# A change to a kernel

A Trainium2 kernel in raw Bass. Each change is traced through the code before it is run; then its result is given, and at the end why.

## The inputs

The reference program's inputs, by name, type and shape:

~~~text
x: float32 [64, 128, 128]
ctx_1024: float32 [64, 77, 128]
fside_BxSxS2_0: float32 [64, 128, 77]
mask_BxSxS2_ff0: float32 [64, 128, 77]
L0_attn_w_qkv: float32 [384, 128]
L0_attn_w_swiglu: float32 [256, 128]
L0_attn_w_out: float32 [128, 128]
L0_xattn_Wq: float32 [128, 128]
L0_xattn_bq: float32 [128]
L0_xattn_Wk: float32 [128, 128]
L0_xattn_bk: float32 [128]
L0_xattn_Wv: float32 [128, 128]
L0_xattn_bv: float32 [128]
L0_xattn_Wo: float32 [128, 128]
L0_xattn_bo: float32 [128]
L0_ffn_router_w: float32 [8, 128]
L0_ffn_expert_bias: float32 [8]
L0_ffn_w1: float32 [8, 256, 128]
L0_ffn_w3: float32 [8, 256, 128]
L0_ffn_w2: float32 [8, 128, 256]
L0_ffn_sw1: float32 [2, 256, 128]
L0_ffn_sw3: float32 [2, 256, 128]
L0_ffn_sw2: float32 [2, 128, 256]
L1_attn_W_in: float32 [128, 512]
L1_attn_b_in: float32 [512]
L1_attn_conv_w: float32 [256, 1, 4]
L1_attn_conv_b: float32 [256]
L1_attn_x_proj_w: float32 [256, 48]
L1_attn_dt_proj_w: float32 [16, 256]
L1_attn_dt_bias: float32 [256]
L1_attn_A_log: float32 [256, 16]
L1_attn_D_param: float32 [256]
L1_attn_W_out: float32 [256, 128]
L1_attn_b_out: float32 [128]
L1_xattn_Wq: float32 [128, 1024]
L1_xattn_bq: float32 [1024]
L1_xattn_Wk: float32 [128, 1024]
L1_xattn_bk: float32 [1024]
L1_xattn_Wv: float32 [128, 1024]
L1_xattn_bv: float32 [1024]
L1_xattn_Wo: float32 [1024, 128]
L1_xattn_bo: float32 [128]
L1_xattn_ln_gamma: float32 [128]
L1_xattn_ln_beta: float32 [128]
L1_ffn_w_gate: float32 [512, 128]
L1_ffn_w_up: float32 [512, 128]
L1_ffn_w_down: float32 [128, 512]
~~~

## The kernel

This version passes the check below. Parts that the changes do not touch are left out, as marked.

~~~python
from contextlib import ExitStack
import numpy as np
import concourse.bass as bass
from concourse import mybir
F32 = mybir.dt.float32
BF16 = mybir.dt.bfloat16
U32 = mybir.dt.uint32
ALU = mybir.AluOpType
ACT = mybir.ActivationFunctionType
AX = mybir.AxisListType
ds = bass.ds
B, T, D = 64, 128, 128
S2 = 77
GB = 4
NG = B // GB
GT = GB * T
ROW = D + 2
REGION = B * T
ET = 256
# ... lines 20 to 29 left out
        self.sem = sem
        self.per_pass = per_pass
    def at(self, done, k):
        return done * self.per_pass + k
def behind(i, n):
    return not isinstance(i, int) or i >= n
def clear_spent(core, sp):
    for signal in core.spent:
        sp.sem_clear(signal.sem)
class Core:
    to_whole = 1.5 * 2.0 ** 23
    def __init__(self, nc, ctx, ins, out):
        self.nc, self.ctx, self.ins, self.out = nc, ctx, ins, out
        self.spent, self.spent_ctx = [], ExitStack()
        self.own, self.own_ctx = [], ExitStack()
    def sb(self, name, shape, dt=F32):
        return self.ctx.enter_context(self.nc.sbuf_tensor(name, shape, dt))
# ... lines 47 to 49 left out
        self.own, self.own_ctx = [], ExitStack()
    def lasting(self, name, per_pass):
        return Signal(self.ctx.enter_context(self.nc.semaphore(name)), per_pass)
    def sig(self, name, per_pass=1):
        self.own.append(Signal(self.own_ctx.enter_context(self.nc.semaphore(name)), per_pass))
        return self.own[-1]
def setup(core):
    nc = core.nc
    with nc.Block() as block:
# ... lines 59 to 70 left out
        def _(pool):
# ... lines 72 to 74 left out
            nc.gpsimd.memset(core.minus_half[:, :], -0.5)
            nc.gpsimd.memset(core.euler[:, :], float(np.e))
            nc.gpsimd.memset(core.ln_eps[:, :], LN_EPS)
# ... lines 78 to 90 stand in the diff
    mean_odd, spread_odd = core.stats[:, :, 4], core.stats[:, :, 5]
    nc.vector.tensor_tensor(gap[:, :], mean_even, mean_odd, ALU.subtract)
    nc.vector.tensor_tensor(core.rstd[:, :], spread_even, spread_odd, ALU.add).then_inc(folded, 1)
    nc.vector.tensor_tensor(core.mean[:, :], mean_even, mean_odd, ALU.add)
    dve.wait_ge(folded, 8 * done + 1)
    nc.vector.scalar_tensor_tensor(gap[:, :], gap[:, :], half_n / 2.0, gap[:, :],
                                   ALU.mult, ALU.mult).then_inc(folded, 1)
    dve.wait_ge(folded, 8 * done + 2)
    nc.vector.tensor_tensor(core.rstd[:, :], core.rstd[:, :], gap[:, :], ALU.add).then_inc(folded, 1)
    dve.wait_ge(folded, 8 * done + 3)
    nc.vector.tensor_scalar(core.rstd[:, :], core.rstd[:, :], 1.0 / D, LN_EPS,
                            ALU.mult, ALU.add).then_inc(folded, 1)
    nc.vector.tensor_scalar(core.mean[:, :], core.mean[:, :], 0.5, None, ALU.mult)
    dve.wait_ge(core.rooted, done + 1)
    nc.vector.reciprocal(root[:, :], root[:, :]).then_inc(folded, 1)
    dve.wait_ge(folded, 8 * done + 5)
    nc.vector.tensor_tensor(turn[:, :], core.rstd[:, :], root[:, :], ALU.mult).then_inc(folded, 1)
    dve.wait_ge(folded, 8 * done + 6)
    nc.vector.scalar_tensor_tensor(turn[:, :], turn[:, :], -0.5, root[:, :],
                                   ALU.mult, ALU.mult).then_inc(folded, 1)
    dve.wait_ge(folded, 8 * done + 7)
    nc.vector.scalar_tensor_tensor(core.rstd[:, :], turn[:, :], 1.5, root[:, :],
                                   ALU.add, ALU.mult).then_inc(folded, 1)
def phase_aft(core):
    nc = core.nc
    x = core.x
    with ExitStack() as ctx:
        def sb(name, shape, dt=F32):
            return ctx.enter_context(nc.sbuf_tensor(name, shape, dt))
        def ps(name, shape, dt=F32):
            return ctx.enter_context(nc.psum_tensor(name, shape, dt))
        core.next_signals()
        def sig(name, per_pass=1):
            return core.sig(name, per_pass)
# ... lines 125 to 153 left out
        x_normed = sig("a_x_normed")
        x_turned = sig("a_x_turned")
# ... lines 156 to 180 left out
        measured = sig("a_measured")
        def on(g):
            return 0 <= g < NG
# ... lines 184 to 186 left out
        block = ctx.enter_context(nc.Block())
# ... lines 188 to 478 left out
        def sb(name, shape, dt=F32):
            return ctx.enter_context(nc.sbuf_tensor(name, shape, dt))
        def ps(name, shape, dt=F32):
            return ctx.enter_context(nc.psum_tensor(name, shape, dt))
        core.next_signals()
        def sig(name, per_pass=1):
            return core.sig(name, per_pass)
        shift = sb("b_shift", [128, B])
# ... lines 487 to 510 left out
        x_normed = sig("b_x_normed")
        bo_added = sig("b_bo_added")
        x_turned = sig("b_x_turned")
        xT_ready = sig("b_xT_ready")
# ... lines 515 to 521 left out
        lowered = sig("b_lowered")
# ... lines 523 to 526 left out
        pT_ready = sig("b_pT_ready", per)
# ... lines 528 to 530 left out
        x_steps = sig("b_x_steps", 2)
        def on(i, k):
            return not isinstance(i, int) or 0 <= i + k < B
# ... lines 534 to 536 left out
        block = ctx.enter_context(nc.Block())
# ... lines 538 to 781 left out
        core.y_dram = nc.dram_tensor("m_y_scratch", [2 * B * T, D], F32, kind="Internal").ap()
        core.tabled = core.lasting("tabled", 1)
        core.rows_scattered = [core.lasting(f"m_scattered{n}", 128) for n in range(5)]
        core.y_scattered = [core.lasting(f"e_scattered{n}", 32) for n in range(8)]
# ... lines 786 to 793 left out
        def sb(name, shape, dt=F32):
            return ctx.enter_context(nc.sbuf_tensor(name, shape, dt))
        def ps(name, shape, dt=F32):
            return ctx.enter_context(nc.psum_tensor(name, shape, dt))
        core.next_signals()
        def sig(name, per_pass=1):
            return core.sig(name, per_pass)
        ones = sb("m_ones", [128, 128])
        which = sb("m_which", [128, top_k, GB * routed])
        shift = sb("m_shift", [128, B])
# ... lines 804 to 820 left out
        index = sb("m_index", [128, slots, top_k * GB], U32)
# ... lines 822 to 841 left out
        shifted = sig("m_shifted", 2)
        x_normed = sig("m_x_normed")
        x_doubled = sig("m_x_doubled")
        ids_set = sig("m_ids_set")
        x_turned = sig("m_x_turned")
        xT_ready = sig("m_xT_ready")
# ... lines 848 to 859 left out
        core.shared_left = left
# ... lines 861 to 1148 left out
def run_experts(core, table, y_dram, block):
# ... lines 1150 to 1152 left out
    with ExitStack() as ctx:
        def sb(name, shape, dt=F32):
            return ctx.enter_context(nc.sbuf_tensor(name, shape, dt))
        def ps(name, shape, dt=F32):
            return ctx.enter_context(nc.psum_tensor(name, shape, dt))
        core.next_signals()
        def sig(name, per_pass=1):
            return core.sig(name, per_pass)
# ... lines 1161 to 1166 left out
        index = sb("e_index", [128, y_slots, lots], U32)
# ... lines 1168 to 1173 left out
        x_turned = sig("e_x_turned")
        xT_ready = sig("e_xT_ready")
# ... lines 1176 to 1346 left out
def phase_scan(core, block):
# ... lines 1348 to 1364 left out
    with ExitStack() as ctx:
        def sb(name, shape, dt=F32):
            return ctx.enter_context(nc.sbuf_tensor(name, shape, dt))
        def ps(name, shape, dt=F32):
            return ctx.enter_context(nc.psum_tensor(name, shape, dt))
        core.next_signals()
        def sig(name, per_pass=1):
            return core.sig(name, per_pass)
        tap_w = core.w["s_taps"]
        shift = sb("s_shift", [128, B])
# ... lines 1375 to 1394 left out
        f_ps = ps("s_f_ps", [128, 2, GT])
# ... lines 1396 to 1401 left out
        measured = sig("s_measured")
# ... lines 1403 to 1418 left out
        cleared = sig("s_cleared", 2)
        x_normed = sig("s_x_normed")
        bo_added = sig("s_bo_added")
        x_turned = sig("s_x_turned")
        xT_ready = sig("s_xT_ready")
# ... lines 1424 to 1445 left out
        summed = sig("s_summed", len(inline))
        y_ready = sig("s_y_ready")
        o_ready = sig("s_o_ready")
        x_steps = sig("s_x_steps")
# ... lines 1450 to 1455 left out
        lots = -(-B * S2 // 128)
        parts = 16 * 128 // 512
        lot_slots, stages = 3, 3
        lotT = sb("s_lotT", [128, lot_slots, 128])
        stage = sb("s_stage", [128, stages, 512])
        core.vp_dram = nc.dram_tensor("c_vp_scratch", [B * S2, 16 * 128], F32, kind="Internal").ap()
        lot_in = [sig(f"s_lot_in{n}", 16) for n in range(lot_slots)]
        core.lot_out = [sig(f"s_lot_out{n}", 16) for n in range(stages)]
        lot_made = sig("s_lot_made")
        lot_taken = sig("s_lot_taken")
        def slots_of(g):
            if g < NG - 2:
# ... lines 1468 to 1994 left out
        def _(pe):
# ... lines 1996 to 2189 left out
            project_res(1, 1, 0)
# ... lines 2191 to 2197 stand in the diff
    per = heads // banks
# ... lines 2199 to 2201 left out
    begin, ahead_x, ahead_turn, ahead_k, ahead_v = 7, 5, 4, 7, 2
# ... lines 2203 to 2209 stand in the diff
        def sig(name, per_pass=1):
            return core.sig(name, per_pass)
# ... lines 2212 to 2223 left out
        inner_stats = sb("c_inner_stats", [128, 6])
# ... lines 2225 to 2231 stand in the diff
        vp_dram, lot_out = core.vp_dram, core.lot_out
        units = -(-B * S2 // 128) * heads * 128 // 512
        s_ps = ps("c_s_ps", [128, banks, 512])
        turn_ps = ps("c_turn_ps", [128, 2, 512])
        f_ps = ps("c_f_ps", [128, 2, 512])
# ... lines 2237 to 2244 left out
        x_normed = sig("c_x_normed")
        kept = sig("c_kept")
        front_ready = sig("c_front_ready")
        front_taken = sig("c_front_taken")
        scored = sig("c_scored")
        top_ready = sig("c_top_ready")
        lowered = sig("c_lowered")
# ... lines 2252 to 2255 left out
        pT_ready = sig("c_pT_ready", 3)
        y_ready = sig("c_y_ready")
        inner_steps = sig("c_inner_steps", 4)
        inner_eps = sig("c_inner_eps")
        inner_rstd = sig("c_inner_rstd")
        scaled = sig("c_scaled", 2)
        summed = sig("c_summed")
        measured = sig("c_measured")
# ... lines 2264 to 2269 stand in the diff
            for i in range(-begin, B + 2):
# ... lines 2271 to 2277 left out
        front = 0
        for i in range(-begin, B + 2):
# ... lines 2280 to 2284 left out
            for kind, what in here:
# ... lines 2286 to 2292 stand in the diff
                if g >= 2:
                    done = key_no[((g - 2) * GB + GB - 1, 3)]
                    sp.wait_ge(front_ready.sem, front_ready.at(done, 1))
# ... lines 2296 to 2299 left out
            def load_values(i):
                stored = min(units, (((i + 1) * S2 - 1) // 128 + 1) * heads * 128 // 512)
                for n, out in enumerate(lot_out):
                    sp.wait_ge(out.sem, out.at(-(-(stored - n) // len(lot_out)), 0))
# ... lines 2304 to 2307 left out
                whole = 128 * (lumps - 1)
                own = vp_dram[i * S2:(i + 1) * S2, :].rearrange("s (h d) -> (s h) d", d=128)
                sp.dma_start(vp[:, i % vp_slots, 0:lumps - 1, :],
                             own[0:whole, :].rearrange("(c p) d -> p c d", p=128)).then_inc(slot.sem, 16)
                sp.dma_start(vp[0:last_lump, i % vp_slots, lumps - 1, :], own[whole:rows, :]).then_inc(slot.sem, 16)
            def step(i):
                if (i + ahead_k + 3) % GB == 0 and on(i + ahead_k + 3):
                    load_group((i + ahead_k + 3) // GB)
                if on(i + ahead_v):
                    load_values(i + ahead_v)
            load_group(0)
            for name in WEIGHTS["q"]:
                sp.dma_start(core.w[name][:], core.ins[name]).then_inc(core.landed["q"].sem, 16)
# ... lines 2321 to 2327 stand in the diff
                pool.wait_ge(x_normed.sem, x_normed.at(i, 1))
                nc.gpsimd.tensor_tensor(x[:, i, :], xs[:, i % 2, :], core.w["c_bo"][:, :],
                                        ALU.add).then_inc(kept.sem, 1)
            def inner_root(i):
                pool.wait_ge(inner_steps.sem, inner_steps.at(i, 3))
                variance = inner_mv[:, i % 2, 1:2]
                nc.gpsimd.tensor_tensor(variance, variance, core.ln_eps[:, :], ALU.add).then_inc(inner_eps.sem, 1)
                pool.wait_ge(inner_eps.sem, inner_eps.at(i, 1))
                nc.gpsimd.tensor_tensor(variance, variance, core.minus_half[:, 0:1],
                                        ALU.pow).then_inc(inner_rstd.sem, 1)
            def gamma_beta(i):
                pool.wait_ge(inner_steps.sem, inner_steps.at(i, 1))
# ... lines 2340 to 2353 left out
            def first_root(g):
                own = slice(g * GB, (g + 1) * GB)
                pool.wait_ge(first_steps.sem, first_steps.at(g, 2))
                variance = first_mv[:, own, 1]
                nc.gpsimd.tensor_tensor(variance, variance, core.ln_eps[:, :].broadcast_to([128, GB]),
# ... lines 2359 to 2368 stand in the diff
                    gamma_beta(i - 1)
# ... lines 2370 to 2375 left out
            nc.gpsimd.tensor_tensor(beta_less_bo[:, :], core.w["c_beta"][:, :], core.w["c_bo"][:, :], ALU.subtract)
# ... lines 2377 to 2382 stand in the diff
                act.wait_ge(front_ready.sem, front_ready.at(x_no[i], 1))
                if i >= xT_slots:
                    act.wait_ge(scored.sem, scored.at(i - xT_slots, 1))
                nc.scalar.activation(xT[:, i % xT_slots, :], f_ps[:, x_no[i] % 2, 0:128],
                                     ACT.Copy, bias=1.0).then_inc(front_taken.sem, 1)
            def take_key(u, n):
# ... lines 2389 to 2393 left out
                nc.scalar.activation(k[:, g % 2, h, :], f_ps[:, mine % 2, 0:GB * S2], ACT.Identity,
                                     bias=core.key_bias[:, h:h + 1]).then_inc(front_taken.sem, 1)
# ... lines 2396 to 2401 left out
            def exp(i):
                act.wait_ge(lowered.sem, lowered.at(i, 1))
                nc.scalar.activation(p[:, i % p_slots, :, :], p[:, i % p_slots, :, :], ACT.Exp,
                                     scale=dk ** -0.5).then_inc(exped.sem, 1)
            def copy_p(i, r):
# ... lines 2407 to 2409 left out
                if r < 2:
                    nc.scalar.activation(pT[:, i % 2, 4 * r:4 * r + 4, :],
                                         turn_ps[:, r, :].rearrange("p (c t) -> p c t", t=128),
                                         ACT.Copy).then_inc(pT_ready.sem, 1)
                else:
# ... lines 2415 to 2420 stand in the diff
                    copy_p(i, 0)
# ... lines 2422 to 2425 left out
                take(middle)
# ... lines 2427 to 2434 stand in the diff
                for el in range(g * GB, (g + 1) * GB):
                    last = nc.vector.bn_stats(core.stats[:, el, :], x[:, el, :])
# ... lines 2437 to 2492 left out
            def round_weights():
# ... lines 2494 to 2504 left out
                for n, w in enumerate(ternary_of):
                    last = nc.vector.tensor_scalar(w[:, :], w[:, :], core.to_whole, 1.0, ALU.subtract, ALU.min)
# ... lines 2507 to 2509 left out
                    nc.vector.tensor_scalar(core.ternary[:, n, :], w[:, :], -1.0, None, ALU.max)
# ... lines 2511 to 2516 stand in the diff
                    first_stats(el // GB + 2)
                if el >= 0 and on(el + 2 * GB) and el % GB == 2:
                    first_fold(el // GB + 2)
# ... lines 2520 to 2524 left out
                if on(i - 1):
# ... lines 2526 to 2533 stand in the diff
                    sum_weights()
# ... lines 2535 to 2537 left out
            first_fold(0)
# ... lines 2539 to 2546 stand in the diff
                if number >= 2:
                    pe.wait_ge(front_taken.sem, front_taken.at(number - 2, 1))
            def turn_x(i):
                pe.wait_ge(x_normed.sem, x_normed.at(i, 1))
# ... lines 2551 to 2578 left out
            def turn_p(i, r):
# ... lines 2580 to 2586 left out
                else:
                    pe.wait_ge(pT_ready.sem, pT_ready.at(i, 1))
# ... lines 2589 to 2592 left out
            def mix(i):
                slot = vp_in[i % vp_slots]
                pe.wait_ge(slot.sem, slot.at(i // vp_slots, 32))
                pe.wait_ge(pT_ready.sem, pT_ready.at(i, 3))
                for c in range(lumps):
# ... lines 2598 to 2603 stand in the diff
                    score(i + 2)
# ... lines 2605 to 2614 left out
                if i == -4:
# ... lines 2616 to 2623 stand in the diff
    inner = inner_blocks * 128
    pairs = B // 2
    half_n = D // 2
    with ExitStack() as ctx:
        def sb(name, shape, dt=F32):
            return ctx.enter_context(nc.sbuf_tensor(name, shape, dt))
        def ps(name, shape, dt=F32):
            return ctx.enter_context(nc.psum_tensor(name, shape, dt))
        core.next_signals()
# ... lines 2633 to 2645 stand in the diff
        h_scale = sb("q_h_scale", [128, 2, 2])
# ... lines 2647 to 2649 left out
        stats = sb("q_stats", [128, GB, 6])
        mean = sb("q_mean", [128, GB])
        gap = sb("q_gap", [128, GB])
        spread = sb("q_spread", [128, GB])
        rstd = sb("q_rstd", [128, GB])
# ... lines 2655 to 2657 left out
        u_ps = ps("q_u_ps", [128, 2, inner])
# ... lines 2659 to 2665 stand in the diff
        scaled = sig("q_scaled")
        xq_ready = sig("q_xq_ready")
        x_turned = sig("q_x_turned")
        xT_ready = sig("q_xT_ready")
        gu_ready = sig("q_gu_ready", 2)
# ... lines 2671 to 2683 left out
        stored = sig("q_stored", 16)
# ... lines 2685 to 2693 stand in the diff
                sp.wait_ge(result_ready.sem, result_ready.at(g, 1))
# ... lines 2695 to 2698 left out
        def _(pool):
            def finish(g):
# ... lines 2701 to 2720 left out
                nc.gpsimd.tensor_tensor(offset[:, :], mean[:, :], rstd[:, :], ALU.mult).then_inc(fin_steps.sem, 1)
# ... lines 2722 to 2729 left out
                finish(g)
# ... lines 2731 to 2761 stand in the diff
                                     scale=x_back[:, g % 2, 2 * s + e, 0:1]).then_inc(silu_ready.sem, 1)
            def rescale_h(k, s, e):
                act.wait_ge(h_steps.sem, h_steps.at(k, 4))
                nc.scalar.activation(h[:, s, e, :], h[:, s, e, :], ACT.Identity, bias=whole[:, 0:1],
                                     scale=h_scale[:, s, e:e + 1]).then_inc(rescaled.sem, 1)
            def copy_h(k, e):
# ... lines 2768 to 2770 left out
                nc.scalar.activation(hqT[:, e, :], hT_ps[e], ACT.Copy).then_inc(hT_ready.sem, 1)
            def step(g):
                for s in range(2):
                    k = 2 * g + s
                    for e in range(2):
                        if on(k, 1):
# ... lines 2777 to 2819 stand in the diff
                dve.wait_ge(silu_ready.sem, silu_ready.at(k, e + 1))
                if behind(k, 2):
                    dve.wait_ge(hq_ready.sem, hq_ready.at(k - 2, e + 1))
                nc.vector.scalar_tensor_tensor(h[:, s, e, :], u_ps[:, e, :], x_back[:, g % 2, 2 * s + e, 1:2],
# ... lines 2824 to 2826 left out
                nc.vector.tensor_reduce(h_top[:, s, e:e + 1], h[:, s, e, :], AX.X, ALU.max,
                                        apply_absolute_value=True).then_inc(h_steps.sem, 1)
# ... lines 2829 to 2861 left out
            def step(g):
                for s in range(2):
                    k = 2 * g + s
                    for e in range(2):
                        if on(k, 1):
                            product(k + 1, g + s, 1 - s, e)
                        if on(k, 0):
# ... lines 2869 to 2896 stand in the diff
                nc.tensor.matmul(g_ps[:, e, :], xqT[:, g % 2, 2 * s + e, :], ternary[:, 0, :], start=True, stop=True)
                nc.tensor.matmul(u_ps[:, e, :], xqT[:, g % 2, 2 * s + e, :], ternary[:, 1, :],
# ... lines 2899 to 2904 stand in the diff
                    cols = slice(128 * b, 128 * (b + 1))
                    last = nc.tensor.transpose(hT_ps[e][:, cols], hq[:, e, cols], ident16[:, :])
# ... lines 2907 to 2912 stand in the diff
                    cols = slice(128 * b, 128 * (b + 1))
                    last = nc.tensor.matmul(o_ps[:, 128 * e:128 * (e + 1)], hqT[:, e, cols], ternary[:, 2, cols],
                                            start=(b == 0), stop=(b == inner_blocks - 1))
                last.then_inc(o_ready.sem, 1)
# ... lines 2917 to 2923 stand in the diff
# ... lines 2924 to 2930 left out
def build(nc, ins, out):
    with ExitStack() as ctx:
        core = Core(nc, ctx, ins, out)
        core.x = core.sb("x", [128, B, 128])
        core.stats = core.sb("stats", [128, B, 6])
        core.mean = core.sb("mean", [128, B])
        core.rstd = core.sb("rstd", [128, B])
        core.stat_gap = core.sb("stat_gap", [128, B])
        core.stat_root = core.sb("stat_root", [128, B])
        core.stat_turn = core.sb("stat_turn", [128, B])
        core.minus_half = core.sb("minus_half", [128, B])
        core.euler = core.sb("euler", [128, 32])
        core.ln_eps = core.sb("ln_eps", [128, 1])
        core.neg_rate = core.sb("neg_rate", [128, 2, 16])
        core.rms_eps = core.sb("rms_eps", [128, 2 * GB])
        core.key_bias = core.sb("key_bias", [128, 16])
        core.decay_rate = core.sb("s_decay_rate", [128, 2, 16])
        core.tap_sum = core.sb("s_tap_sum", [128, 2])
        core.conv_bias = core.sb("s_conv_bias", [128, 2])
        core.early = core.sb("s_early", [128, 2, 3])
        core.skip_w = core.sb("s_skip_w", [128, 2, 128])
        core.folded = ctx.enter_context(nc.semaphore("folded"))
        core.rooted = ctx.enter_context(nc.semaphore("rooted"))
        core.rows_dram = nc.dram_tensor("m_rows_scratch", [FILLS * 128 * FILL_ROWS, ROW], F32, kind="Internal").ap()
        core.filled = Landed(ctx.enter_context(nc.semaphore("filled")), FILLS)
        core.x_early = [Landed(ctx.enter_context(nc.semaphore(f"x_early{g}")), 1) for g in range(EARLY)]
        core.w = {}
        core.landed = {phase: Landed(ctx.enter_context(nc.semaphore(f"weights_{phase}")), len(names))
                       for phase, names in WEIGHTS.items()}
# ... lines 2960 to 2967 left out
        core.fill = layer0.enter_context(nc.sbuf_tensor("fill", [128, FILL_ROWS, ROW], F32))
        core.ident, core.upper = core.w["ident"], core.w["upper"]
# ... lines 2970 to 2977 left out
        core.ident16 = core.sb("q_ident16", [128, 128], BF16)
# ... lines 2979 to 2986 stand in the diff
    def __init__(self, sem, count):
        self.sem = sem
        self.value = 16 * count
# ... lines 2990 to 3080 left out
~~~

## The check

Each version is built for the chip and then run in the instruction-level simulator with its race detector on. The run must end, and the outputs must be finite and agree with the reference within bounds. A version can fail by a data race, a semaphore race, a deadlock, NaN or inf, wrong values, a read of memory that it has not written, or a refusal by the build. The simulator fills memory that was never written with NaN and refuses most reads of bytes that still belong to an earlier tile.

## Change 1, to the kernel above

~~~diff
--- before.py
+++ after.py
@@ -78,13 +78,13 @@
             nc.gpsimd.memset(core.rms_eps[:, 0:GB], 4 * RMS_EPS)
             nc.gpsimd.memset(core.rms_eps[:, GB:2 * GB], RMS_EPS)
 def root_of_spread(core, act, name):
-    done = "abc".index(name)
+    done = "ab".index(name)
     act.wait_ge(core.folded, 8 * done + 4)
     core.nc.scalar.activation(core.stat_root[:, :], core.rstd[:, :], ACT.Sqrt).then_inc(core.rooted, 1)
 def finish_statistics(core, dve, name):
     nc = core.nc
     half_n = D // 2
-    done = "abc".index(name)
+    done = "ab".index(name)
     folded = core.folded
     gap, root, turn = core.stat_gap, core.stat_root, core.stat_turn
     mean_even, spread_even = core.stats[:, :, 1], core.stats[:, :, 2]
@@ -2191,7 +2191,7 @@
             project_res(1, 1, 1)
             around(pe, body)
             project_out(NG - 1, 1)
-def phase_cross1(core):
+def phase_cross1(core, block):
     nc = core.nc
     x = core.x
     heads, dk, banks = 16, 64, 4
@@ -2203,7 +2203,7 @@
     p_slots, xT_slots, vp_slots = 2, 4, 3
     with ExitStack() as ctx:
         def sb(name, shape, dt=F32):
-            return ctx.enter_context(nc.sbuf_tensor(name, shape, dt))
+            return core.late_ctx.enter_context(nc.sbuf_tensor(name, shape, dt))
         def ps(name, shape, dt=F32):
             return ctx.enter_context(nc.psum_tensor(name, shape, dt))
         core.next_signals()
@@ -2225,7 +2225,12 @@
         inner_mv = sb("c_inner_mv", [128, 2, 2])
         spare = sb("c_spare", [128, 1])
         first_mv = sb("c_first_mv", [128, B, 2])
+        late_shift = sb("c_late_shift", [128, GB])
+        row_mv, shift = core.row_mv, core.shift
+        x_top, x_scale, x_back = core.x_top, core.x_scale, core.x_back
+        x_scaled, xq, xqT = core.x_scaled, core.xq, core.xqT
         ones = sb("c_ones", [128, 128])
+        silu_first = sb("c_silu_first", [128, 1])
         w_sum = sb("c_w_sum", [128, 3])
         w_scale = sb("c_w_scale", [128, 3])
         ternary_of = [core.w[name] for name in ("q_wg", "q_wu", "q_wd")]
@@ -2264,6 +2269,30 @@
         first_steps = sig("c_first_steps", 2)
         first_eps = sig("c_first_eps")
         first_rstd = sig("c_first_rstd")
+        late_folded = sig("c_late_folded")
+        late_eps = sig("c_late_eps")
+        late_rstd = sig("c_late_rstd")
+        late_product = sig("c_late_product")
+        late_shifted = sig("c_late_shifted")
+        early_normed = sig("c_early_normed")
+        early_steps = sig("c_early_steps", 3)
+        early_back = sig("c_early_back")
+        early_scaled = sig("c_early_scaled")
+        early_whole = sig("c_early_whole")
+        early_turned = sig("c_early_turned")
+        early_copied = sig("c_early_copied")
+        core.late_shifted, core.late_folded = late_shifted, late_folded
+        core.early_copied, core.early_back = early_copied, early_back
+        core.early_normed, core.early_steps, core.early_scaled = early_normed, early_steps, early_scaled
+        core.early_whole, core.early_turned = early_whole, early_turned
+        core.last_lowered, core.last_inner = lowered, inner_steps
+        core.last_turned = pT_ready
+        core.cross_measured, core.cross_summed = measured, summed
+        normed_at = {24: 0, 28: 1, 32: 2, 36: 3}
+        peak_at = {26: 0, 30: 1, 46: 2}
+        rescale_at = {40: 0, 61: 1}
+        whole_at = {42: 0, 62: 1}
+        turned_at = {60: 0, 63: 1}
         def on(i):
             return 0 <= i < B
         def over_steps(step):
@@ -2286,7 +2315,6 @@
                 {"key": key_no, "x": x_no}[kind][what] = front
                 front += 1
             plan[i] = (here[:1], here[1:3], here[3:])
-        block = ctx.enter_context(nc.Block())
         @block.sync
         def _(sp):
             def load_group(g):
@@ -2321,7 +2349,6 @@
             for i in range(-begin, B + 2):
                 step(i)
             clear_spent(core, sp)
-            sp.wait_ge(core.landed["q"].sem, core.landed["q"].value)
         @block.gpsimd
         def _(pool):
             def keep(i):
@@ -2359,10 +2386,26 @@
                                         ALU.add).then_inc(first_eps.sem, 1)
                 pool.wait_ge(first_eps.sem, first_eps.at(g, 1))
                 nc.gpsimd.tensor_tensor(variance, variance, core.minus_half[:, own], ALU.pow).then_inc(first_rstd.sem, 1)
+            def late_root(g):
+                own = slice(g * GB, (g + 1) * GB)
+                variance = row_mv[:, own, 1]
+                pool.wait_ge(late_folded.sem, late_folded.at(g, 1))
+                nc.gpsimd.tensor_tensor(variance, variance, core.ln_eps[:, :].broadcast_to([128, GB]),
+                                        ALU.add).then_inc(late_eps.sem, 1)
+                pool.wait_ge(late_eps.sem, late_eps.at(g, 1))
+                nc.gpsimd.tensor_tensor(variance, variance, core.minus_half[:, own], ALU.pow).then_inc(late_rstd.sem, 1)
+                pool.wait_ge(late_rstd.sem, late_rstd.at(g, 1))
+                nc.gpsimd.tensor_tensor(late_shift[:, :], row_mv[:, own, 0], variance,
+                                        ALU.mult).then_inc(late_product.sem, 1)
+                pool.wait_ge(late_product.sem, late_product.at(g, 1))
+                nc.gpsimd.tensor_scalar(shift[:, own], late_shift[:, :], -1.0, None,
+                                        ALU.mult).then_inc(late_shifted.sem, 1)
             def step(i):
                 el = i + ahead_x
                 if el >= 0 and on(el + 2 * GB) and el % GB == 3:
                     first_root(el // GB + 2)
+                if i >= GB + 2 and (i - 2) % GB == 0:
+                    late_root((i - 2) // GB - 1)
                 if on(i + ahead_x):
                     keep(i + ahead_x)
                 if on(i - 1):
@@ -2377,6 +2420,7 @@
             nc.gpsimd.memset(core.whole[:, :], core.to_whole)
             nc.gpsimd.memset(ones[:, :], 1.0).then_inc(ones_ready.sem, 1)
             over_steps(step)
+            late_root(NG - 1)
         @block.scalar
         def _(act):
             def take_x(i):
@@ -2415,6 +2459,24 @@
                     nc.scalar.activation(pT[:, i % 2, lumps - 2, :], turn_ps[:, 0, 0:128], ACT.Copy)
                     nc.scalar.activation(pT[0:last_lump, i % 2, lumps - 1, :], turn_ps[0:last_lump, 0, 128:256],
                                          ACT.Copy).then_inc(pT_ready.sem, 1)
+            def early_normalise(g):
+                act.wait_ge(late_shifted.sem, late_shifted.at(g, 1))
+                for i in range(g * GB, (g + 1) * GB):
+                    last = nc.scalar.activation(x[:, i, :], x[:, i, :], ACT.Identity, bias=shift[:, i:i + 1],
+                                                scale=row_mv[:, i, 1:2])
+                last.then_inc(early_normed.sem, 1)
+            def early_rescale(g):
+                act.wait_ge(early_steps.sem, early_steps.at(g, 3))
+                if g == 1:
+                    act.wait_ge(early_whole.sem, early_whole.at(0, 1))
+                for j in range(GB):
+                    last = nc.scalar.activation(x_scaled[:, j, :], x[:, g * GB + j, :], ACT.Identity,
+                                                bias=core.whole[:, 0:1], scale=x_scale[:, g % 2, j:j + 1])
+                last.then_inc(early_scaled.sem, 1)
+            def early_copy(g):
+                act.wait_ge(early_turned.sem, early_turned.at(g, 1))
+                nc.scalar.activation(xqT[:, g, :, :].rearrange("p b t -> p (b t)"), f_ps[:, g, :],
+                                     ACT.Copy).then_inc(early_copied.sem, 1)
             def step(i):
                 early, middle, late = plan[i]
                 if on(i):
@@ -2427,8 +2489,14 @@
                 if on(i + 2):
                     exp(i + 2)
                 take(late)
+                if i in normed_at:
+                    early_normalise(normed_at[i])
+                if i in rescale_at:
+                    early_rescale(rescale_at[i])
+                if i in turned_at:
+                    early_copy(turned_at[i])
             over_steps(step)
-            root_of_spread(core, act, "c")
+            nc.scalar.activation(silu_first[:, :], core.ln_eps[:, :], ACT.Silu)
         @block.vector
         def _(dve):
             def first_stats(g):
@@ -2511,6 +2579,32 @@
             def measure(i):
                 dve.wait_ge(summed.sem, summed.at(i, 1))
                 nc.vector.bn_stats(core.stats[:, i, :], x[:, i, :]).then_inc(measured.sem, 1)
+            def late_fold(g):
+                dve.wait_ge(measured.sem, measured.at(g * GB + GB - 1, 1))
+                for el in range(g * GB, (g + 1) * GB):
+                    last = nc.vector.bn_aggr(row_mv[:, el, :], core.stats[:, el, :])
+                last.then_inc(late_folded.sem, 1)
+            def early_peak(g):
+                dve.wait_ge(early_normed.sem, early_normed.at(g, 1))
+                nc.vector.tensor_reduce(x_top[:, g % 2, :], x[:, g * GB:(g + 1) * GB, :], AX.X, ALU.max,
+                                        apply_absolute_value=True).then_inc(early_steps.sem, 1)
+                dve.wait_ge(early_steps.sem, early_steps.at(g, 1))
+                nc.vector.tensor_scalar(x_top[:, g % 2, :], x_top[:, g % 2, :], 1e-5, 1.0 / 127.0, ALU.max,
+                                        ALU.mult).then_inc(early_steps.sem, 1)
+                dve.wait_ge(early_steps.sem, early_steps.at(g, 2))
+                if g == 2:
+                    dve.wait_ge(early_scaled.sem, early_scaled.at(0, 1))
+                nc.vector.reciprocal(x_scale[:, g % 2, :], x_top[:, g % 2, :]).then_inc(early_steps.sem, 1)
+            def back_of_first():
+                nc.vector.tensor_tensor(x_back[:, 0, :, :], x_top[:, 0, :].unsqueeze(2).broadcast_to([128, GB, 2]),
+                                        core.w_mean[:, 0:2].unsqueeze(1).broadcast_to([128, GB, 2]),
+                                        ALU.mult).then_inc(early_back.sem, 1)
+            def whole_of(g):
+                dve.wait_ge(early_scaled.sem, early_scaled.at(g, 1))
+                if g == 1:
+                    dve.wait_ge(early_turned.sem, early_turned.at(0, 1))
+                nc.vector.tensor_scalar(xq[:, :, :], x_scaled[:, :, :], core.to_whole, 127.0, ALU.subtract,
+                                        ALU.min).then_inc(early_whole.sem, 1)
             def step(i):
                 el = i + ahead_x
                 if el >= 0 and on(el + 2 * GB) and el % GB == 0:
@@ -2526,8 +2620,16 @@
                     inner_norm(i - 1)
                 if on(i + 2):
                     sums(i + 2)
-                if on(i - 2):
+                if on(i - 2) and i - 2 < B - 1:
                     measure(i - 2)
+                if i >= GB + 2 and (i - 2) % GB == 0:
+                    late_fold((i - 2) // GB - 1)
+                if i in peak_at:
+                    early_peak(peak_at[i])
+                if i == 44:
+                    back_of_first()
+                if i in whole_at:
+                    whole_of(whole_at[i])
                 if on(i):
                     inner_sum(i)
                 if i == -5:
@@ -2539,8 +2641,6 @@
             first_stats(1)
             first_fold(1)
             over_steps(step)
-            dve.wait_ge(measured.sem, measured.at(B - 1, 1))
-            finish_statistics(core, dve, "c")
         @block.tensor
         def _(pe):
             def follow(number):
@@ -2598,6 +2698,13 @@
                     last = nc.tensor.matmul(y_ps, pT[0:width(c), i % 2, c, :], vp[0:width(c), i % vp_slots, c, :],
                                             start=(c == 0), stop=(c == lumps - 1))
                 last.then_inc(y_ready.sem, 1)
+            def early_turn(g):
+                pe.wait_ge(early_whole.sem, early_whole.at(g, 1))
+                pe.wait_ge(front_taken.sem, front_taken.at(front - 1, 1))
+                for j in range(GB):
+                    last = nc.tensor.matmul(f_ps[:, g, 128 * j:128 * (j + 1)], xq[:, j, :], core.ident16[:, :],
+                                            start=True, stop=True)
+                last.then_inc(early_turned.sem, 1)
             def step(i):
                 early, middle, late = plan[i]
                 if on(i + 2):
@@ -2616,8 +2723,10 @@
                     pe.wait_ge(ones_ready.sem, ones_ready.at(0, 1))
                     pe.wait_ge(prep_steps.sem, prep_steps.at(0, 1))
                     nc.tensor.matmul(sum_ps, ones[:, :], w_sum[:, :], start=True, stop=True).then_inc(sum_ready.sem, 1)
+                if i in turned_at:
+                    early_turn(turned_at[i])
             over_steps(step)
-def phase_quantised(core):
+def phase_quantised(core, block):
     nc = core.nc
     x = core.x
     inner_blocks = 4
@@ -2633,13 +2742,9 @@
         def sig(name, per_pass=1):
             return core.sig(name, per_pass)
         ident16, ternary, w_mean, whole = core.ident16, core.ternary, core.w_mean, core.whole
-        shift = sb("q_shift", [128, B])
-        x_top = sb("q_x_top", [128, 2, GB])
-        x_scale = sb("q_x_scale", [128, 2, GB])
-        x_back = sb("q_x_back", [128, 2, GB, 2])
-        x_scaled = sb("q_x_scaled", [128, GB, 128])
-        xq = sb("q_xq", [128, GB, 128], BF16)
-        xqT = sb("q_xqT", [128, 2, GB, 128], BF16)
+        shift, row_mv = core.shift, core.row_mv
+        x_top, x_scale, x_back = core.x_top, core.x_scale, core.x_back
+        x_scaled, xq, xqT = core.x_scaled, core.xq, core.xqT
         silu = sb("q_silu", [128, 2, inner])
         h = sb("q_h", [128, 2, 2, inner])
         h_top = sb("q_h_top", [128, 2, 2])
@@ -2659,7 +2764,6 @@
         hT_ps = [ps(f"q_hT_ps{e}", [128, 2 * inner], BF16)[:, 0:inner] for e in range(2)]
         xT_ps = ps("q_xT_ps", [128, 2 * GB * 128], BF16)[:, 0:GB * 128]
         o_ps = ps("q_o_ps", [128, 512])
-        shifted = sig("q_shifted")
         x_normed = sig("q_x_normed")
         x_steps = sig("q_x_steps", 3)
         back_ready = sig("q_back_ready")
@@ -2685,9 +2789,8 @@
         def on(k, d, count=pairs):
             return 0 <= k + d < count
         def around(eng, step):
-            for g in range(-4, NG + 2):
+            for g in range(-1, NG + 2):
                 step(g)
-        block = ctx.enter_context(nc.Block())
         @block.sync
         def _(sp):
             for g in range(NG):
@@ -2731,31 +2834,33 @@
         @block.scalar
         def _(act):
             def normalise(g):
-                if g == 0:
-                    act.wait_ge(shifted.sem, shifted.at(0, 1))
+                act.wait_ge(core.late_shifted.sem, core.late_shifted.at(g, 1))
                 for i in range(g * GB, (g + 1) * GB):
                     last = nc.scalar.activation(x[:, i, :], x[:, i, :], ACT.Identity, bias=shift[:, i:i + 1],
-                                                scale=core.rstd[:, i:i + 1])
+                                                scale=row_mv[:, i, 1:2])
                 last.then_inc(x_normed.sem, 1)
             def rescale_x(g):
-                act.wait_ge(x_steps.sem, x_steps.at(g, 3))
-                act.wait_ge(x_normed.sem, x_normed.at(g, 1))
-                if g >= 1:
-                    act.wait_ge(xq_ready.sem, xq_ready.at(g - 1, 1))
+                if g >= 3:
+                    act.wait_ge(x_steps.sem, x_steps.at(g - 3, 3))
+                    act.wait_ge(xq_ready.sem, xq_ready.at(g - 3, 1))
+                else:
+                    act.wait_ge(core.early_steps.sem, core.early_steps.at(g, 3))
+                    act.wait_ge(core.early_whole.sem, core.early_whole.at(g - 1, 1))
                 for j in range(GB):
                     last = nc.scalar.activation(x_scaled[:, j, :], x[:, g * GB + j, :], ACT.Identity,
                                                 bias=whole[:, 0:1], scale=x_scale[:, g % 2, j:j + 1])
                 last.then_inc(scaled.sem, 1)
             def copy_x(g):
-                act.wait_ge(x_turned.sem, x_turned.at(g, 1))
-                if g >= 2:
-                    act.wait_ge(gu_ready.sem, gu_ready.at(2 * (g - 2) + 1, 2))
+                act.wait_ge(x_turned.sem, x_turned.at(g - 2, 1))
+                act.wait_ge(gu_ready.sem, gu_ready.at(2 * (g - 2) + 1, 2))
                 nc.scalar.activation(xqT[:, g % 2, :, :].rearrange("p b t -> p (b t)"), xT_ps,
                                      ACT.Copy).then_inc(xT_ready.sem, 1)
             def gate(k, g, s, e):
                 act.wait_ge(gu_ready.sem, gu_ready.at(k, e + 1))
-                if s == 0 and e == 0:
-                    act.wait_ge(back_ready.sem, back_ready.at(g, 1))
+                if s == 0 and e == 0 and g >= 1:
+                    act.wait_ge(back_ready.sem, back_ready.at(g - 1, 1))
+                elif s == 0 and e == 0:
+                    act.wait_ge(core.early_back.sem, core.early_back.at(0, 1))
                 if behind(k, 1):
                     act.wait_ge(produced.sem, produced.at(k - 1, e + 1))
                 nc.scalar.activation(silu[:, e, :], g_ps[:, e, :], ACT.Silu,
@@ -2777,43 +2882,59 @@
                             gate(k + 1, g + s, 1 - s, e)
                         if on(k, 0):
                             rescale_h(k, s, e)
-                    if s == 0 and on(g, 2, NG):
+                    if s == 0 and g >= 0 and on(g, 2, NG):
                         rescale_x(g + 2)
-                    if s == 1 and on(g, 4, NG):
+                    if s == 1 and g >= 0 and on(g, 4, NG):
                         normalise(g + 4)
                     if on(k, 0):
                         copy_h(k, 0)
-                    if s == 1 and on(g, 2, NG):
+                    if s == 1 and g >= 0 and on(g, 2, NG):
                         copy_x(g + 2)
                     if on(k, 0):
                         copy_h(k, 1)
             around(act, step)
         @block.vector
         def _(dve):
-            nc.vector.scalar_tensor_tensor(shift[:, :], core.mean[:, :], -1.0, core.rstd[:, :],
-                                           ALU.mult, ALU.mult).then_inc(shifted.sem, 1)
+            def measure_last():
+                dve.wait_ge(core.cross_summed.sem, core.cross_summed.at(B - 1, 1))
+                nc.vector.bn_stats(core.stats[:, B - 1, :], x[:, B - 1, :]).then_inc(core.cross_measured.sem, 1)
+            def fold_last():
+                dve.wait_ge(core.cross_measured.sem, core.cross_measured.at(B - 1, 1))
+                for el in range(B - GB, B):
+                    last = nc.vector.bn_aggr(row_mv[:, el, :], core.stats[:, el, :])
+                last.then_inc(core.late_folded.sem, 1)
             def peak_x(g):
-                dve.wait_ge(x_normed.sem, x_normed.at(g, 1))
+                if g >= 4:
+                    dve.wait_ge(x_normed.sem, x_normed.at(g - 4, 1))
+                else:
+                    dve.wait_ge(core.early_normed.sem, core.early_normed.at(g, 1))
                 nc.vector.tensor_reduce(x_top[:, g % 2, :], x[:, g * GB:(g + 1) * GB, :], AX.X, ALU.max,
                                         apply_absolute_value=True).then_inc(x_steps.sem, 1)
-                dve.wait_ge(x_steps.sem, x_steps.at(g, 1))
+                dve.wait_ge(x_steps.sem, x_steps.at(g - 3, 1))
                 nc.vector.tensor_scalar(x_top[:, g % 2, :], x_top[:, g % 2, :], 1e-5, 1.0 / 127.0, ALU.max,
                                         ALU.mult).then_inc(x_steps.sem, 1)
-                dve.wait_ge(x_steps.sem, x_steps.at(g, 2))
-                if g >= 2:
-                    dve.wait_ge(scaled.sem, scaled.at(g - 2, 1))
+                dve.wait_ge(x_steps.sem, x_steps.at(g - 3, 2))
+                if g >= 4:
+                    dve.wait_ge(scaled.sem, scaled.at(g - 4, 1))
+                else:
+                    dve.wait_ge(core.early_scaled.sem, core.early_scaled.at(1, 1))
                 nc.vector.reciprocal(x_scale[:, g % 2, :], x_top[:, g % 2, :]).then_inc(x_steps.sem, 1)
             def back_x(g):
-                dve.wait_ge(x_steps.sem, x_steps.at(g, 2))
+                if g >= 3:
+                    dve.wait_ge(x_steps.sem, x_steps.at(g - 3, 2))
+                else:
+                    dve.wait_ge(core.early_steps.sem, core.early_steps.at(g, 2))
                 if g >= 2:
                     dve.wait_ge(silu_ready.sem, silu_ready.at(2 * g - 3, 2))
                 nc.vector.tensor_tensor(x_back[:, g % 2, :, :], x_top[:, g % 2, :].unsqueeze(2).broadcast_to([128, GB, 2]),
                                         w_mean[:, 0:2].unsqueeze(1).broadcast_to([128, GB, 2]),
                                         ALU.mult).then_inc(back_ready.sem, 1)
             def whole_x(g):
-                dve.wait_ge(scaled.sem, scaled.at(g, 1))
-                if g >= 1:
-                    dve.wait_ge(x_turned.sem, x_turned.at(g - 1, 1))
+                dve.wait_ge(scaled.sem, scaled.at(g - 2, 1))
+                if g >= 3:
+                    dve.wait_ge(x_turned.sem, x_turned.at(g - 3, 1))
+                else:
+                    dve.wait_ge(core.early_turned.sem, core.early_turned.at(1, 1))
                 nc.vector.tensor_scalar(xq[:, :, :], x_scaled[:, :, :], core.to_whole, 127.0, ALU.subtract,
                                         ALU.min).then_inc(xq_ready.sem, 1)
             def product(k, g, s, e):
@@ -2869,28 +2990,39 @@
                             whole_h(k, s, e)
                     if on(k, 1):
                         scales_h(k + 1, 1 - s)
-                    if s == 0 and on(g, 1, NG):
+                    if s == 0 and g >= 0 and on(g, 1, NG):
                         back_x(g + 1)
-                    if s == 1 and on(g, 3, NG):
+                    if s == 1 and g >= 0 and on(g, 3, NG):
                         peak_x(g + 3)
+                    if k == -1:
+                        measure_last()
+                    if k == 0:
+                        fold_last()
                     if on(k, -1):
                         leave(k - 1, g - 1 + s, 1 - s)
                     if on(k, 1):
                         back_h(k + 1, 1 - s)
-                    if s == 0 and on(g, 2, NG):
+                    if s == 0 and g >= 0 and on(g, 2, NG):
                         whole_x(g + 2)
             around(dve, step)
         @block.tensor
         def _(pe):
             def turn_x(g):
-                pe.wait_ge(xq_ready.sem, xq_ready.at(g, 1))
-                if behind(g, 1):
-                    pe.wait_ge(xT_ready.sem, xT_ready.at(g - 1, 1))
+                pe.wait_ge(xq_ready.sem, xq_ready.at(g - 2, 1))
+                if g >= 3:
+                    pe.wait_ge(xT_ready.sem, xT_ready.at(g - 3, 1))
+                else:
+                    pe.wait_ge(core.early_copied.sem, core.early_copied.at(1, 1))
                 for j in range(GB):
                     last = nc.tensor.transpose(xT_ps[:, 128 * j:128 * (j + 1)], xq[:, j, :], ident16[:, :])
                 last.then_inc(x_turned.sem, 1)
             def up(k, g, s, e):
-                pe.wait_ge(xT_ready.sem, xT_ready.at(g, 1))
+                if g >= 2:
+                    pe.wait_ge(xT_ready.sem, xT_ready.at(g - 2, 1))
+                else:
+                    pe.wait_ge(core.early_copied.sem, core.early_copied.at(g, 1))
+                if k == 0:
+                    pe.wait_ge(core.last_lowered.sem, core.last_lowered.at(B - 1, 1))
                 if behind(k, 1):
                     pe.wait_ge(silu_ready.sem, silu_ready.at(k - 1, e + 1))
                     pe.wait_ge(produced.sem, produced.at(k - 1, e + 1))
@@ -2899,6 +3031,9 @@
                                  start=True, stop=True).then_inc(gu_ready.sem, 1)
             def turn_h(k, e):
                 pe.wait_ge(hq_ready.sem, hq_ready.at(k, e + 1))
+                if k == 0 and e == 0:
+                    pe.wait_ge(core.last_turned.sem, core.last_turned.at(B - 1, 3))
+                    pe.wait_ge(core.last_inner.sem, core.last_inner.at(B - 1, 1))
                 if behind(k, 1):
                     pe.wait_ge(hT_ready.sem, hT_ready.at(k - 1, e + 1))
                 for b in range(inner_blocks):
@@ -2907,6 +3042,8 @@
                 last.then_inc(h_turned.sem, 1)
             def down(k, e):
                 pe.wait_ge(hT_ready.sem, hT_ready.at(k, e + 1))
+                if k == 0 and e == 0:
+                    pe.wait_ge(core.early_copied.sem, core.early_copied.at(1, 1))
                 if behind(k, 1):
                     pe.wait_ge(added.sem, added.at(k - 1, 2))
                 for b in range(inner_blocks):
@@ -2917,7 +3054,7 @@
             def step(g):
                 for s in range(2):
                     k = 2 * g + s
-                    if s == 1 and on(g, 2, NG):
+                    if s == 1 and g >= 0 and on(g, 2, NG):
                         turn_x(g + 2)
                     for e in range(2):
                         if on(k, 2):
@@ -2979,8 +3116,18 @@
         core.ternary = core.sb("q_ternary", [128, 3, 512], BF16)
         core.w_mean = core.sb("q_w_mean", [128, 3])
         core.whole = core.sb("q_whole", [128, 1])
-        phase_cross1(core)
-        phase_quantised(core)
+        core.row_mv = core.sb("q_row_mv", [128, B, 2])
+        core.shift = core.sb("q_shift", [128, B])
+        core.x_top = core.sb("q_x_top", [128, 2, GB])
+        core.x_scale = core.sb("q_x_scale", [128, 2, GB])
+        core.x_back = core.sb("q_x_back", [128, 2, GB, 2])
+        core.x_scaled = core.sb("q_x_scaled", [128, GB, 128])
+        core.xq = core.sb("q_xq", [128, GB, 128], BF16)
+        core.xqT = core.sb("q_xqT", [128, 2, GB, 128], BF16)
+        core.late_ctx = ctx.enter_context(ExitStack())
+        with nc.Block() as block:
+            phase_cross1(core, block)
+            phase_quantised(core, block)
         core.spent_ctx.close()
         core.own_ctx.close()
 class Landed:
~~~

### Trace

1. Inventory, in diff order.
- Statistics names: "abc" becomes "ab".
- Cross phase: takes a shared `block`; its SBUF tiles go to `core.late_ctx`, its PSUM stays in its own `ctx`. New: `late_shift`, `silu_first`, twelve semaphores, step tables.
- `sp`: the final wait on `landed["q"]` goes.
- Pool: `late_root`. ACT: `early_normalise`, `early_rescale`, `early_copy`, a Silu. DVE: `late_fold`, `early_peak`, `back_of_first`, `whole_of`; the whole-x fold goes. PE: `early_turn` into `f_ps`.
- Quantised phase: same block, loop from -1, early groups skipped, indices shifted, waits on cross signals.
- Build: eight tiles become lasting; one block holds both phases.

2. Late statistics. `(i - 2) % GB == 0` with i >= 6 gives i=6 → g=0, i=34 → g=7, i=62 → g=14. At i=6 DVE has just issued `measure(4)`, and the fold needs `measured.at(3, 1)`. Measures end at element 62 in this phase. Element 63 is `measure_last`, at k=-1, and g=15 is `fold_last`, at k=0, each after a wait. Every group is folded exactly once.

3. Could Pool's `late_root(NG - 1)` block the DVE work that feeds it? It waits for `late_folded` 16, from DVE at k=0. Before that DVE needs `silu_ready` for k=0, from ACT `gate(0)`, from PE `up(0)`. Those need `early_copied`, `early_back` and `last_lowered`, none of them from Pool after its loop. `cross_summed.at(B - 1, 1)` belongs to the cross work, finished before the late root. There is no cycle.

4. Pool's own chain waits on `late_eps`, `late_rstd`, `late_product`, so each cross-instruction read has a completion wait. `late_shift` has one slot, but the next writer is behind three such waits. The operands are SBUF, legal for GpSimd.

5. Early groups. ACT normalises groups 0..3 at 24, 28, 32, 36; group 3's root is issued at i=18. Peaks 0, 1, 2 use slots 0, 1, 0. Is slot 0 overwritten before its back scale is taken? `back_of_first` is at 44 and `early_peak(2)` at 46 on the same DVE queue, and in between DVE waits for `inner_steps` of its own later work. The reciprocal into `x_scale` slot 0 waits `early_scaled.at(0, 1)`.

6. `x_scaled` and `xq` have one copy. Rescale 0 at 40, whole 0 at 42, turn 0 and copy 0 at 60. Rescale 1 at 61 waits `early_whole` 1; whole 1 at 62 waits `early_scaled` 2 and `early_turned` 1; turn 1 at 63 waits `early_whole` 2; copy 1 at ACT 63. PE's step 63 needs DVE's step 62, and ACT's copy is the last act of its step, so the chain advances.

7. `early_turn` writes `f_ps[:, g, :]`, 512 fp32, one bank. `front_taken.at(front - 1, 1)` uses the final `front`, so every earlier content has been copied out. With `ahead_turn` 4 the last x turn is at step 59, before 60. Four `start=True` matmuls share a bank, but none accumulates later, so clearing the bits does no harm. bf16 operands are right; integers up to 127 are exact.

8. First trips of the quantised counters. ACT at g=0: `rescale_x(2)` waits `early_steps.at(2, 3)` = 9 and `early_whole` 2. DVE `whole_x(2)`: `scaled.at(0, 1)`, `early_turned` 2. PE `turn_x(2)`: `xq_ready.at(0, 1)`, `early_copied` 2. ACT `copy_x(2)`: `x_turned.at(0, 1)` and `gu_ready` for k=1, freeing slot 0.
Group 3: `peak_x(3)` waits `early_normed` 4 and `early_scaled` 2, after `back_x(1)` read slot 1. Then `x_steps.at(0, …)`, `xq_ready.at(0, 1)`, `x_turned.at(0, 1)`. These are consistent.
Group 15: `normalise(15)` at g=11 gives `x_normed` 12, and `peak_x(15)` waits `at(11, 1)` = 12. The counts match.

9. `back_ready`: `back_x(1)` is its first increment and `gate` at g=1 waits `at(0, 1)`. g=0 takes `early_back`. `rescale_x` loses its `x_normed` wait, but for g >= 4 `x_steps` comes from a DVE chain that waited `x_normed`, and `x_steps` for g=3 and `early_steps` for g=2 from ones that waited `early_normed`.

10. PSUM without the barrier. Cross: `s_ps` 4 banks, `turn_ps` 2, `f_ps` 2, eight in all. Quantised: `g_ps` 2, `u_ps` 2, `hT_ps` 2, `xT_ps` 1, `o_ps` 1. In that order `g_ps`/`u_ps` fall on `s_ps`, guarded by `last_lowered.at(B - 1, 1)`. `hT_ps` falls on `turn_ps`, guarded by `last_turned` 3 and `last_inner` 1. `xT_ps` and `o_ps` fall on `f_ps`, guarded by `early_copied` 2. The lines placing `g_ps` and `y_ps` are left out. The Trainium skill's page "PSUM — Partial Sum Buffer" says different engines must be kept apart by bank and quadrant, and these guards do it by bank.

11. Removed waits. The block barrier also covered weights, `ternary`, `w_mean`, `whole` and `ident16`. `whole` is set by Pool before its loop and reaches ACT through `late_shifted`. `ternary` and `w_mean` are early DVE work, and `ternary` reaches PE through `early_whole`. The wait for q weights before `sum_weights` is left out; it must exist, as the weights are processed mid-phase.

12. SBUF. Cross tiles now coexist with quantised ones, which were formerly allocated over them. `silu` is 4 KiB and `h` 8 KiB, the rest smaller. The cross total is left out, so no sum can be formed.

13. Semaphores. `clear_spent(core, sp)` clears the scan's signals at the end of `sp`'s cross program. If `next_signals` then frees those numbers, quantised signals may take them, and PE's `gu_ready` has no printed edge from the clear. In time, `sp` clears after the loads for element 63, whose slot frees at element 60, well before `lowered` 64. The bodies of `next_signals` and of the allocator are left out, so reuse is unproved. The expert and scan phases already share a block and hand signals on this way. It remains the main doubt.

14. Weighing. Counters, slots and bank guards all trace correctly. The riskiest new access is PE's write of `g_ps` over score banks, closed by `core.last_lowered.at(B - 1, 1)`. Residual risks are an unordered semaphore clear, then SBUF space. The forecast is a pass.

Verdict before the run: it passes the check (chance of passing: 66 in 100).

### Result

The version failed with a semaphore race.

~~~text
SemaphoreRace: PE (I-38399) increments semaphore 158:q_o_ready from 0 to 1 but is not ordered after SP (I-28212), which cleared it: on hardware the increment may land before that and be discarded.
~~~

## Trying a fix

Step 13 already found this. Semaphore 158, now q_o_ready, is among the scan signals that SP clears (I-28212) after its cross loop. With the barrier gone, nothing orders PE's increment (I-38399) after that clear. The repair tried here supplies that order before any engine uses a quantised signal.

~~~diff
--- before.py
+++ after.py
@@ -2334,4 +2334,7 @@
                     sp.wait_ge(y_ready.sem, y_ready.at(i - vp_slots, 1))
                     sp.wait_ge(slot.sem, slot.at(i // vp_slots, 0))
+                if i == B - 1:
+                    clear_spent(core, sp)
+                    core.handed = (slot.sem, slot.at(i // vp_slots, 32))
                 whole = 128 * (lumps - 1)
                 own = vp_dram[i * S2:(i + 1) * S2, :].rearrange("s (h d) -> (s h) d", d=128)
@@ -2349,5 +2352,4 @@
             for i in range(-begin, B + 2):
                 step(i)
-            clear_spent(core, sp)
         @block.gpsimd
         def _(pool):
@@ -2834,4 +2836,5 @@
         @block.scalar
         def _(act):
+            act.wait_ge(*core.handed)
             def normalise(g):
                 act.wait_ge(core.late_shifted.sem, core.late_shifted.at(g, 1))
@@ -2896,4 +2899,5 @@
         @block.vector
         def _(dve):
+            dve.wait_ge(*core.handed)
             def measure_last():
                 dve.wait_ge(core.cross_summed.sem, core.cross_summed.at(B - 1, 1))
@@ -3008,4 +3012,5 @@
         @block.tensor
         def _(pe):
+            pe.wait_ge(*core.handed)
             def turn_x(g):
                 pe.wait_ge(xq_ready.sem, xq_ready.at(g - 2, 1))
~~~

SP now clears after its last `lot_out` waits and before the value loads of element 63. PE, ACT and DVE wait for both loads, a count of 32 in that pass, so their quantised signals follow the clear. Pool inherits the order through `late_root(NG - 1)` and DVE's `fold_last`. No cycle appears, since the loads need only earlier mixes. Left-out uses of scan signals, or a fault hidden in SBUF or PSUM sharing, keep some doubt. Chance of passing: 76 in 100.

The patched version passed the check.

The run confirms that the patched version passes; it was not run on a chip. The patch cures the race and keeps the merged block. PE's added wait only repeats what `mix` awaits for element 63; no run tested it, or those of ACT and DVE, alone. The cause's link from `q_o_ready` to a scan signal rests on the left-out `next_signals`. The forecast's "the loads need only earlier mixes" is too narrow: SP also waits for `lot_out` and, in `load_group`, `front_ready`.

## Why change 1 failed

A semaphore number may be raised for its next owner only after the clear that ends its last use. The Trainium skill's architecture page says that engines synchronise only through semaphores, so the order from SP's clear to PE's increment needs a chain of waits, or a barrier, that starts after the clear. Before the change the end of the cross phase's own `nc.Block()` stood there. SP's cross loads, which PE awaits through `vp_in`, were all issued before the clear and gave no such chain.

That an unordered increment can be lost on hardware is the message's statement. A lost one would leave later waits on `o_ready` short. SP likely clears well before PE gets there, so how often a chip would suffer is open.

The trace in hindsight. Step 13 reached the place and let it go. It noted that the clear had "no printed edge" to a quantised increment, then leaned on time ("`sp` clears after the loads for element 63") and on the expert and scan phases handing signals on "this way". Being early is not an order, and the step never compared where those phases place their clear. The printed code already showed the gap: `clear_spent(core, sp)` is SP's last cross instruction, and the diff deletes both phases' `block = ctx.enter_context(nc.Block())`.

Step 11 listed what the barrier had covered (weights, `ternary`, `w_mean`, `whole`, `ident16`) and omitted the semaphore clear. Step 14 then named PE's write of `g_ps` as the riskiest new access, although that write is guarded, and left the unordered clear as a residual risk under a forecast of a pass. Step 13's example was `gu_ready`, while the message names `q_o_ready`. The space doubt of step 12 did not come true: the patched version keeps the same tiles and passes.

To carry over. When two phases are merged into one block, trace each semaphore clear to each engine's first use (increment or wait) of any signal that may reuse its number, and require an order between them: program order where one engine does both, otherwise a barrier or a chain of waits that starts after the clear; if the clear is moved earlier, check which spent signals are still awaited.
